# A change to a kernel

A Trainium2 kernel in raw Bass. Each change is traced through the code before it is run; then its result is given, and at the end why.

## The inputs

From the reference program:

~~~python
kernel_name = 'mk_decoder_postln_d2_seqx_r8_3e023a'
~~~

The reference program's inputs, by name, type and shape:

~~~text
x: float32 [4, 512, 128]
ctx_1024: float32 [4, 77, 128]
L0_attn_ln_gamma: float32 [128]
L0_attn_ln_beta: float32 [128]
L0_attn_Wq: float32 [128, 1024]
L0_attn_Wk: float32 [128, 1024]
L0_attn_Wv: float32 [128, 1024]
L0_attn_Wo: float32 [1024, 128]
L0_xattn_Wq: float32 [128, 1024]
L0_xattn_bq: float32 [1024]
L0_xattn_Wk: float32 [128, 1024]
L0_xattn_bk: float32 [1024]
L0_xattn_Wv: float32 [128, 1024]
L0_xattn_bv: float32 [1024]
L0_xattn_Wo: float32 [1024, 128]
L0_xattn_bo: float32 [128]
L0_xattn_ln_gamma: float32 [128]
L0_xattn_ln_beta: float32 [128]
L0_ffn_router_w: float32 [8, 128]
L0_ffn_w1: float32 [8, 512, 128]
L0_ffn_b1: float32 [8, 512]
L0_ffn_w2: float32 [8, 128, 512]
L0_ffn_b2: float32 [8, 128]
L1_attn_Wq: float32 [128, 1024]
L1_attn_Wk: float32 [128, 1024]
L1_attn_Wv: float32 [128, 1024]
L1_attn_Wg: float32 [128, 1024]
L1_attn_Wa: float32 [128, 16]
L1_attn_ba: float32 [16]
L1_attn_Wo: float32 [1024, 128]
L1_attn_gn_w: float32 [1024]
L1_attn_gn_b: float32 [1024]
L1_xattn_Wq: float32 [128, 512]
L1_xattn_Wk: float32 [128, 512]
L1_xattn_Wv: float32 [128, 512]
L1_xattn_Wo: float32 [512, 128]
L1_xattn_bo: float32 [128]
L1_ffn_Wr: float32 [128, 8]
L1_ffn_br: float32 [8]
L1_ffn_W1: float32 [8, 128, 256]
L1_ffn_b1: float32 [8, 256]
L1_ffn_W2: float32 [8, 256, 128]
L1_ffn_b2: float32 [8, 128]
~~~

## The kernel

This version passes the check below. Parts that the changes do not touch are left out, as marked.

~~~python
from contextlib import ExitStack
import concourse.bass as bass
from concourse import mybir
P = 128
ALU = mybir.AluOpType
ACT = mybir.ActivationFunctionType
AX = mybir.AxisListType.X
F32 = mybir.dt.float32
BF16 = mybir.dt.bfloat16
U32 = mybir.dt.uint32
F32R = mybir.dt.float32r
NB = 4
S = 512
NT = S // P
D = 128
DH = 64
C = 77
H = 16
NPAIR = H // 2
HX1 = 8
E = 8
FT0 = 4
FT1 = 2
EPS = 1e-5
UNITS = H * NT
# ... lines 26 to 35 stand in the diff
PW = H * C + P - C + 1
COLS = {}
_n = 0
for _name, _w in (("ln_g", 1), ("ln_b", 1), ("bq", 8), ("bk", 8), ("bv", 8), ("bo0", 1),
                  ("gn_w", 8), ("gn_b", 8), ("bo1", 1)):
    COLS[_name] = (_n, _n + _w)
    _n += _w
NCOLS = _n
# ... lines 44 to 51 stand in the diff
    with ExitStack() as ctx:
        def sb(name, shape, dt=F32):
            return ctx.enter_context(nc.sbuf_tensor(name, shape, dt))
        sems = {}
        def sem(name):
            if name not in sems:
                sems[name] = ctx.enter_context(nc.semaphore(name))
            return sems[name]
        bank = [ctx.enter_context(nc.psum_tensor(f"bank{i}", [P, S], F32)) for i in range(8)]
        x_all = sb("x_all", [P, NB * NT, D])
        xT_all = sb("xT_all", [P, NB, S])
        yT = sb("yT", [P, S])
        res = sb("res", [P, NT, D])
# ... lines 65 to 67 left out
        W0 = sb("W0", [P, 8192])
# ... lines 69 to 74 left out
        mask = sb("mask", [P, S], BF16)
        ident_b = sb("ident_b", [P, P], BF16)
        sel = sb("sel", [P, H], BF16)
# ... lines 78 to 81 left out
        rt = sb("rt", [P, 12, 4, 8])
        ri = sb("ri", [P, 4, 8], U32)
        work = sb("work", [P, WORK])
        gat = sb("gat", [P, 2 * NT * 2 * D])
        oh = sb("oh", [P, NB * NT * 2 * E])
        rk = sb("rk", [P, NB * NT * 2])
        ef = sb("ef", [P, NB * NT * 2])
# ... lines 89 to 100 stand in the diff
            return cols[:, COLS[name][0] + i:COLS[name][0] + i + 1]
        def const(name, src=cst, start=0):
            a, b = CONSTS[name]
            return src[:, a - start:b - start]
        ident = const("ident")
        upto = const("upto")
        after = const("after")
        block = const("block")
        iota = const("iota")
        def carve(at, n, count=1):
            return [work[:, at + i * n:at + (i + 1) * n] for i in range(count)], at + n * count
# ... lines 112 to 120 left out
        (kdB,), a = carve(0, NPAIR * NB * 2 * C)
        (vcB,), a = carve(a, NB * H * DH)
        (ptB,), a = carve(a, H * S)
        pB, a = carve(a, PW, 3)
        q_at = a = (max(a, end_a) + 7) // 8 * 8
        (qTB,), a = carve(a, NPAIR * S)
# ... lines 127 to 140 stand in the diff
        vD, a = carve(0, NT * S, 2)
        qTD, a = carve(a, S, 2)
        kTD, a = carve(a, S, 2)
# ... lines 144 to 163 left out
        def v3(ap, n):
            return ap.rearrange("p (n k) -> p n k", n=n)
        wqA, wkA, wvA, woA = (W0[:, i * 1024:(i + 1) * 1024] for i in range(4))
        wqB, wkB, wvB, woB = (W1[:, i * 1024:(i + 1) * 1024] for i in range(4))
        wM = [W0[:, i * WIDE:(i + 1) * WIDE] for i in range(NW)]
# ... lines 169 to 171 left out
        Q, K, V_, GATE = range(4)
        D_SPLITS = [(V_, 0), (Q, 0), (K, 0), (GATE, 0), (V_, 1), (Q, 1), (K, 1), (GATE, 1)]
        wqE, wkE, wvE, woE = (W0[:, i * 512:(i + 1) * 512] for i in range(4))
        ctxT = sb("ctxT", [P, NB * C])
        def out_w(ph):
            return {0: woA, 1: woB, 3: woD, 4: woE}[ph]
        def o_slot(w, p):
            if w // NB == 3:
                s = (8 * (w % NB) + p) % 12
                return OT[:, s, :] if s < 8 else oxD[s - 8]
# ... lines 182 to 194 stand in the diff
                if 0 <= k < 5:
                    for s in range(2 * k, 2 * k + 2):
                        tail(w0 + b, s)
        def tail_steps(w):
            if w // NB in (1, 4) and w % NB < NB - 1:
                return (0, 2, 4, 6, 8)
            return TAIL[(w + 1) // NB]
        V_STEPS = ((49, 51, 57, 59), (17, 19, 25, 27))
        def yn(w):
            return w if w < PC else w - NB
        def out_pieces(w):
            return 4 if w < NB - 1 else 1
        y_ready, yT_ready, yt_ready = sem("y_ready"), sem("yT_ready"), sem("yt_ready")
        x_ready, xTp_ready, xT_ready = sem("x_ready"), sem("xTp_ready"), sem("xT_ready")
        dve_chain, act_chain, pool_chain = sem("dve_chain"), sem("act_chain"), sem("pool_chain")
        dma_in = {k: sem("dma_" + k) for k in ("x0", "x", "small", "masks", "late", "woA",
                                               "A", "B", "D", "E", "zero", "out")}
        consts_ready = sem("consts_ready")
        def loaded(eng, what, n=1):
            eng.wait_ge(dma_in[what], 16 * n)
# ... lines 215 to 221 stand in the diff
            for name, value in ENDS[ph - 1]:
                eng.wait_ge(sem(name), value)
        def per_pair(a, m_, b):
            n = NT * m_["k"]
            return a[:, b * n:(b + 1) * n].rearrange("p (t k) -> p t k", t=NT)
# ... lines 227 to 229 left out
        def pair(m_, b, t, k):
            i = (b * NT + t) * m_["k"] + k
            return slice(i, i + 1)
        def gathered(m_, b, t, k):
            i = ((b % (4 // m_["k"])) * NT + t) * m_["k"] + k
            return gat[:, i * D:(i + 1) * D]
        owner = {}
        where = {}
# ... lines 238 to 251 left out
        def _(sp):
            sp.dma_start(x_all[:, 0:4, :], T["x"][0].rearrange("(t p) d -> p t d", p=P)).then_inc(dma_in["x0"], 16)
            for i, n in ((0, "L0_attn_Wq"), (2, "L0_attn_Wv")):
                sp.dma_start(W0[:, i * 1024:(i + 1) * 1024], T[n]).then_inc(dma_in["A"], 16)
            for b in range(1, NB):
                sp.dma_start(x_all[:, 4 * b:4 * b + 4, :], T["x"][b].rearrange("(t p) d -> p t d", p=P))\
                    .then_inc(dma_in["x"], 16)
            sp.dma_start(v3(woA, 8), T["L0_attn_Wo"].rearrange("(n p) d -> p n d", p=P)).then_inc(dma_in["woA"], 16)
            sp.dma_start(rows[:, :], T["rows"].partition_broadcast(P)).then_inc(dma_in["late"], 16)
            sp.dma_start(rw[:, :], T["narrow"]).then_inc(dma_in["late"], 16)
            sp.dma_start(ctxT[:, :], T["ctxT"]).then_inc(dma_in["B"], 16)
            for i, n in enumerate(("L0_xattn_Wq", "L0_xattn_Wk", "L0_xattn_Wv")):
                sp.dma_start(W1[:, i * 1024:(i + 1) * 1024], T[n]).then_inc(dma_in["B"], 16)
            sp.dma_start(v3(woB, 8), T["L0_xattn_Wo"].rearrange("(n p) d -> p n d", p=P)).then_inc(dma_in["B"], 16)
            sp.wait_ge(sem("zeroed"), 1)
            zeros = T["xs"].rearrange("(p n) d -> p (n d)", p=P)
            wide = XS_ROWS // P * D
# ... lines 269 to 289 stand in the diff
            sp.dma_start(v3(woD, 8), T["L1_attn_Wo"].rearrange("(n p) d -> p n d", p=P)).then_inc(dma_in["D"], 16)
            moe_weights(MOE[2])
            enter(sp, 3)
            for i, n in enumerate(("L1_xattn_Wq", "L1_xattn_Wk", "L1_xattn_Wv")):
                sp.dma_start(W0[:, i * 512:(i + 1) * 512], T[n]).then_inc(dma_in["E"], 16)
            sp.dma_start(v3(woE, 4), T["L1_xattn_Wo"].rearrange("(n p) d -> p n d", p=P)).then_inc(dma_in["E"], 16)
            moe_weights(MOE[5])
            for b in range(NB):
                sp.wait_ge(x_ready, PF + b + 1)
                sp.dma_start(T["out"][b].rearrange("(t p) d -> p t d", p=P), x_all[:, 4 * b:4 * b + 4, :])\
                    .then_inc(dma_in["out"], 16)
            sp.wait_ge(dma_in["out"], 16 * NB)
        @block_ctx.tensor
        def _(pe):
            mm = nc.tensor.matmul
            def tail(w, s, last=False):
                ph = w // NB
                at = tail_steps(w)
                k, pieces = s - at[0], out_pieces(w)
                if 0 <= k < pieces and ph in (0, 1, 3, 4):
# ... lines 310 to 316 left out
                    if k == pieces - 1:
                        m.then_inc(y_ready, 1)
                if s == at[1]:
                    pe.wait_ge(yT_ready, yn(w) + 1)
                    out = take_next(pe, ("yt", w), sem("sum_done"), yn(w) + 1)
# ... lines 322 to 471 left out
            def cross(ph):
                c = CROSS[ph]
                n, w0 = c["n"], c["w0"]
# ... lines 475 to 497 left out
            def moe_logits(m_, b):
                n, r = m_["n"], m_["r"]
                pe.wait_ge(xT_ready, m_["w0"] - NB + b + 1)
                out = take_next(pe, (n + "lg", b), sem("M_lg"), m_["b0"] + b + 1)
                for t in range(NT):
                    m = mm(out[:, t * E:(t + 1) * E], xT_all[:, b, t * P:(t + 1) * P], rw[:, r * E:(r + 1) * E],
                           start=True, stop=True)
                m.then_inc(sem("M_lgp"), 1)
            def moe_prefix(m_, b):
                pe.wait_ge(sem("M_oh"), m_["b0"] + b + 1)
                out = take_next(pe, (m_["n"] + "pre", b), sem("M_prer"), m_["b0"] + b + 1)
                n = NT * E
                mm(out[:, 0:n], upto, msum[:, :], start=True, stop=True)
                mm(out[:, n:2 * n], upto, msum[:, :], start=True, stop=False)
# ... lines 512 to 527 stand in the diff
                pe.wait_ge(sem("M_h"), J + 1)
                out = take(pe, 3 + J % 2, sem("M_y"), J + 1)
                for f in range(ft):
                    m = mm(out[:, 0:D], hTM[J % 3][:, f * P:(f + 1) * P], wM[J % NW][:, (ft + f) * P:(ft + f + 1) * P],
                           start=(f == 0), stop=(f == ft - 1))
# ... lines 533 to 553 stand in the diff
                for t in range(NT):
                    m = mm(out[:, t * H:(t + 1) * H], xT_all[:, b, t * P:(t + 1) * P], rw[:, 16:32], start=True, stop=True)
                m.then_inc(sem("d_al"), 1)
            def d_sums(b):
# ... lines 558 to 564 left out
                mm(out[:, 64:128], after, spD[3], start=True, stop=True).then_inc(sem("d_lcp"), 1)
# ... lines 566 to 569 left out
            def d_v(b, hf, t):
# ... lines 571 to 573 left out
                r, at = slice(t * P, (t + 1) * P), V_ * 1024 + hf * S
                mm(out[:, :], xh_D[b % 2][:, r], wD_high[:, at:at + S], start=True, stop=False)
                mm(out[:, :], xl_D[b % 2][:, r], wD_high[:, at:at + S], start=False, stop=False)
                mm(out[:, :], xh_D[b % 2][:, r], W1_low[:, at:at + S], start=False, stop=True).then_inc(sem("d_vp"), 1)
# ... lines 578 to 625 left out
            def d_out(g):
# ... lines 627 to 631 left out
                for c in range(NT):
# ... lines 633 to 635 left out
                    for hh in range(2):
                        at = hh * S + c * P
# ... lines 638 to 641 left out
            def d_mean(k, i):
                pe.wait_ge(sem("d_gs"), 2 * k + i + 1)
                out = take_next(pe, ("d_gn", 2 * k + i), sem("d_gr"), 2 * k + i + 1)
                src = gnD[0][:, 4 * (k % 2):4 * (k % 2) + 4] if i == 0 else gnD[2][:, 0:4]
# ... lines 646 to 705 left out
        def _(act):
            A = nc.scalar.activation
            chain = [0]
            def link(ins):
                chain[0] += 1
                ins.then_inc(act_chain, 1)
                act.wait_ge(act_chain, chain[0])
            def tail(w, s):
                ph, b = w // NB, w % NB
                at = tail_steps(w)
                if s == at[0] + out_pieces(w) - 1:
                    act.wait_ge(y_ready, yn(w) + 1)
                    if w:
                        act.wait_ge(yt_ready, yn(w))
                    src = where["y", w]
                    if ph in (1, 4):
                        A(yT[:, :], src[:, :], ACT.Identity, bias=col("bo0" if ph == 1 else "bo1")).then_inc(yT_ready, 1)
                    else:
                        A(yT[:, :], src[:, :], ACT.Copy).then_inc(yT_ready, 1)
                if s == at[4]:
                    keep_xT(w)
# ... lines 727 to 813 left out
            def cross_q(c, b):
# ... lines 815 to 817 left out
                for p in range(np_):
                    k = np_ * b + p
                    act.wait_ge(sem(n + "_qp"), k + 1)
                    src = where[n + "q", k][:, :]
# ... lines 822 to 833 left out
            def cross_o(c, b):
                n, np_ = c["n"], c["np"]
                act.wait_ge(y_ready, yn(c["w0"]) + b)
                for p in range(np_):
                    k = np_ * b + p
                    act.wait_ge(sem(n + "_pv"), k + 1)
                    src = where[n + "o", k][:, :]
# ... lines 841 to 856 left out
            def cross(ph):
                c = CROSS[ph]
                n, w0 = c["n"], c["w0"]
# ... lines 860 to 881 left out
            def moe_exp(m_, b):
                n = m_["n"]
                act.wait_ge(sem("M_d"), m_["b0"] + b + 1)
                if n == "C":
                    A(lnv[:, 4, :], lnv[:, 3, :], ACT.Exp).then_inc(sem("M_e"), 1)
                else:
                    A(rt[:, 2, :, :], rt[:, 1, :, :], ACT.Exp).then_inc(sem("M_e"), 1)
# ... lines 889 to 908 stand in the diff
                link(A(spD[2], spD[1], ACT.Exp, scale=-1.0))
                A(spD[2], spD[2], ACT.Ln, bias=1.0).then_inc(sem("d_ln"), 1)
            def d_kdec(b):
# ... lines 912 to 914 left out
                A(kdecD[b % 2], lcD[b % 2][:, 64:128], ACT.Exp, scale=-1.0).then_inc(sem("d_kdec"), 1)
            def d_v(b, hf, t):
# ... lines 917 to 920 left out
                A(v3(vD[hf], NT)[:, t, :], where["d_v", n][:, :], ACT.Copy).then_inc(sem("d_vs"), 1)
            def d_decays(g):
# ... lines 923 to 927 left out
                A(elD[g % 3], bank[0][:, :], ACT.Exp, scale=-1.0).then_inc(sem("d_el"), 1)
# ... lines 929 to 939 left out
            def d_tanh(g, i):
                src = where["d_p", g, i][:, :]
# ... lines 942 to 1014 left out
        def _(dve):
            V = nc.vector
            chain = [0]
            def link(ins):
                chain[0] += 1
                ins.then_inc(dve_chain, 1)
                dve.wait_ge(dve_chain, chain[0])
            def ln_stats(src):
                for t in range(NT):
                    i = V.bn_stats(bn[:, t, :], src[:, t, :])
                link(i)
                for t in range(NT):
                    i = V.bn_aggr(mv[:, t, :], bn[:, t, :])
                link(i)
                link(V.tensor_scalar(lnv[:, 0, :], mv[:, :, 1], EPS, None, ALU.add))
# ... lines 1030 to 1036 left out
            def ln_rstd():
                rsqrt(lnv[:, 0, :], lnv[:, 2, :], lnv[:, 1, :])
            def ln_apply(src, dst, rstd=True):
                if rstd:
                    ln_rstd()
                for t in range(NT):
                    i = V.tensor_scalar(dst[:, t, :], src[:, t, :], mv[:, t, 0:1], lnv[:, 1, t:t + 1],
                                        ALU.subtract, ALU.mult)
                return i
            def tail(w, s):
                ph, b = w // NB, w % NB
                at = tail_steps(w)
                x = x_all[:, 4 * b:4 * b + 4, :]
                if s == at[1]:
                    dve.wait_ge(yt_ready, yn(w) + 1)
                    V.tensor_tensor(res[:, :, :], x, v3(where["yt", w][:, :], NT), ALU.add).then_inc(sem("sum_done"), 1)
                    if not spread_norm(w):
                        dve.wait_ge(sem("sum_done"), yn(w) + 1)
                        ln_stats(res)
                if spread_norm(w):
                    if s == at[1] + 1:
                        dve.wait_ge(sem("sum_done"), yn(w) + 1)
# ... lines 1059 to 1065 stand in the diff
                        ln_apply(res, res).then_inc(sem("B_own"), 1)
                    if s == at[3]:
                        dve.wait_ge(sem("B_sum2"), b + 1)
                        ln_stats(res)
                        ln_apply(res, x).then_inc(x_ready, 1)
                elif s == at[2]:
                    ln_apply(res, x).then_inc(x_ready, 1)
            def split_rows(src, n, dst, read):
                link(V.tensor_copy(dst[0:n, :], src))
                V.tensor_tensor(spl_r[0:n, :], src, dst[0:n, :], ALU.subtract).then_inc(sem(read[0]), 1)
# ... lines 1076 to 1093 left out
            ln_apply(x_all[:, 0:4, :], v3(xn, NT)).then_inc(sem("a_xn"), 1)
# ... lines 1095 to 1097 left out
            V.tensor_copy(sel[:, :], const("sel", masks_in, NKEPT))
            V.tensor_copy(mask[:, :], const("mask", masks_in, NKEPT)).then_inc(consts_ready, 1)
# ... lines 1100 to 1118 left out
            def cross_k(c):
# ... lines 1120 to 1122 left out
                for p in range(c["np"]):
                    dve.wait_ge(sem(n + "_kp"), p + 1)
                    src = where[n + "k", p]
# ... lines 1126 to 1157 left out
            def cross(ph):
                c = CROSS[ph]
                n, w0 = c["n"], c["w0"]
# ... lines 1161 to 1185 left out
            def moe_route1(m_, b):
# ... lines 1187 to 1189 left out
                src = v3(where[n + "lg", b][:, 0:4 * E], 4)
                if n == "C":
                    V.tensor_copy(lg, src).then_inc(sem("M_lg"), 1)
                    dve.wait_ge(sem("M_lg"), m_["b0"] + b + 1)
# ... lines 1194 to 1203 left out
                    V.tensor_tensor(lg, src, br, ALU.add).then_inc(sem("M_lg"), 1)
                    dve.wait_ge(sem("M_lg"), m_["b0"] + b + 1)
                    link(V.tensor_reduce(rt[:, 3, :, 0], lg, AX, ALU.max))
                    V.tensor_tensor(rt[:, 1, :, :], lg, bc(rt[:, 3, :, 0:1]), ALU.subtract).then_inc(sem("M_d"), 1)
            def moe_chosen(m_, b):
                K = m_["k"]
# ... lines 1210 to 1218 left out
            def moe_route2(m_, b):
                dve.wait_ge(sem("M_e"), m_["b0"] + b + 1)
# ... lines 1221 to 1238 left out
            def moe_rank(m_, b):
                K, n = m_["k"], NT * E
                dve.wait_ge(sem("M_pre"), m_["b0"] + b + 1)
                src = where[m_["n"] + "pre", b]
# ... lines 1243 to 1321 stand in the diff
                dve.wait_ge(x_ready, m_["w0"] + b)
                dve.wait_ge(sem(f"M_g{b}"), 16 * NT * 2 + 16 * NT * (m_["b0"] // NB))
                for k in range(m_["k"]):
                    for t in range(NT):
                        i = V.scalar_tensor_tensor(out=res[:, t, :], in0=gathered(m_, b, t, k), scalar=w[:, t, k:k + 1],
                                                   in1=(res if k else x)[:, t, :], op0=ALU.mult, op1=ALU.add)
                    if k == m_["k"] - 1:
                        i.then_inc(sem("M_cb"), 1)
                        dve.wait_ge(sem("M_cb"), m_["b0"] + b + 1)
                    else:
                        link(i)
                ln_stats(res)
                ln_apply(res, x).then_inc(x_ready, 1)
            def d_split_x(b):
                dve.wait_ge(xT_ready, PC + b + 1)
# ... lines 1337 to 1343 left out
            def d_z(b):
                dve.wait_ge(sem("d_al"), b + 1)
                ba = rows[:, ROWS["ba"][0]:ROWS["ba"][1]].unsqueeze(1).to_broadcast([P, NT, H])
                V.tensor_tensor(v3(spD[0], NT), v3(where["d_al", b][:, 0:64], NT), ba, ALU.add).then_inc(sem("d_z"), 1)
# ... lines 1348 to 1507 left out
        def _(pool):
            G = nc.gpsimd
            chain = [0]
            def link(ins):
                chain[0] += 1
# ... lines 1513 to 1519 stand in the diff
                    .then_inc(sem("a_n"), 1)
            def tail(w, s):
                b = w % NB
                if w // NB == 1 and s == tail_steps(w)[2]:
                    pool.wait_ge(sem("B_own"), b + 1)
                    g, bb = (rows[:, ROWS[k][0]:ROWS[k][1]].unsqueeze(1).to_broadcast([P, NT, D]) for k in ("xg", "xb"))
                    link(G.tensor_tensor(res[:, :, :], res[:, :, :], g, ALU.mult))
                    link(G.tensor_tensor(res[:, :, :], res[:, :, :], bb, ALU.add))
                    G.tensor_tensor(res[:, :, :], res[:, :, :], x_all[:, 4 * b:4 * b + 4, :], ALU.add)\
                        .then_inc(sem("B_sum2"), 1)
            def cross(ph):
# ... lines 1531 to 1539 left out
                G.memset(kd[DH:P, 0:c["np"], :, 0, :], 0.0).then_inc(sem(n + "_zero"), 1)
                if ph == 1:
                    enter(pool, ph)
                G.memset(vcB[DH:P, :], 0.0).then_inc(sem(n + "_zero"), 1)
# ... lines 1544 to 1547 left out
                hs = 2 * c["np"]
                for u in range(NB * NT + 3):
                    if 1 <= u < NB * NT + 1:
                        pool.wait_ge(sem(n + "_r"), u)
                        i = (u - 1) % 3
                        p = v3(pB[i][:, 0:hs * C], hs)
# ... lines 1554 to 1598 stand in the diff
                for i in range(2):
                    z = G.memset(stD[i], 0.0)
                z.then_inc(sem("d_zero"), 1)
# ... lines 1602 to 1608 stand in the diff
                    G.tensor_tensor(qeD[g % 3], qTD[g % 2], elD[g % 3], ALU.mult).then_inc(sem("d_qe"), 1)
            cross(1)
            moe(2)
# ... lines 1612 to 1614 left out
def kernel(**inputs):
# ... lines 1616 to 1618 left out
    I = {k: np.asarray(v) for k, v in inputs.items()}
# ... lines 1620 to 1631 left out
        return np.concatenate([a, b, c, np.broadcast_to(b2, (P, E, D))], axis=2)
# ... lines 1633 to 1639 left out
    arrays["narrow"] = np.concatenate([I["L0_ffn_router_w"].T, I["L1_ffn_Wr"], I["L1_attn_Wa"]], axis=1)
    i = np.arange(P)
    c = np.zeros((P, NCONSTS), np.float32)
    c[:, 0:128] = np.eye(P)
    c[:, 128:256] = i[:, None] <= i[None, :]
    c[:, 256:384] = i[:, None] > i[None, :]
# ... lines 1646 to 1653 stand in the diff
    arrays["consts"] = c
    nc = bacc.Bacc("TRN2", target_bir_lowering=False, num_devices=1)
    T = {}
    feed = {}
    for k, a in arrays.items():
        a = np.ascontiguousarray(a)
# ... lines 1660 to 1666 stand in the diff
    return r.results[0]["out_0"]
~~~

## The check

Each version is built for the chip and then run in the instruction-level simulator with its race detector on. The run must end, and the outputs must be finite and agree with the reference within bounds. A version can fail by a data race, a semaphore race, a deadlock, NaN or inf, wrong values, a read of memory that it has not written, or a refusal by the build. The simulator fills memory that was never written with NaN and refuses most reads of bytes that still belong to an earlier tile. The race detector takes semaphore waits and drains, with what follows from them, as order. Queue order serves between TensorE's matmuls and transposes, except in the row-tile case below; on another engine it does not order a compute instruction's write after an earlier compute instruction's read, whatever the distance. It also counts as data races, when nothing orders them, two engines on one PSUM bank and 32-partition quadrant, reads included; two matmuls from different row tiles of one tiling mode into one bank and quadrant; and two Pool instructions in which different Q7 cores both read or both write the same 16 partitions, the cores being counted from each operand's start partition. A wait on an engine's compute instruction covers its earlier compute instructions. Most reads of SBUF or PSUM bytes last written under another tensor's name are refused, padding included.

## Change 1, to the kernel above

~~~diff
--- before.py
+++ after.py
@@ -26,10 +26,14 @@
 PB, PC, PD, PE_, PF = 4, 8, 12, 16, 20
 WORKS = 24
 WORK = 25376
-CAP = 2048
-TILES0 = (2 * NB * S + E * (P - 1)) // P
-TILES1 = (NB * S + E * (P - 1)) // P
-XS_ROWS = (E - 1) * CAP + TILES0 * P
+NG = 3
+CAPS = (NG * S, (NB - NG) * S)
+def tile_bound(k):
+    return [(k * c + E * (P - 1)) // P for c in CAPS]
+TILES0, TILES1 = tile_bound(2), tile_bound(1)
+XS_AT = (0, (E - 1) * CAPS[0] + TILES0[0] * P)
+XS_ROWS = XS_AT[1] + (E - 1) * CAPS[1] + TILES0[1] * P
+NX = 6
 NW = 7
 WIDE = FT0 * 2 * P + FT0 + P
 WIDE1 = FT1 * 2 * P + FT1 + P
@@ -44,8 +48,7 @@
 ROWS = {"xg": (0, 128), "xb": (128, 256), "ba": (256, 272), "br": (272, 280)}
 NROWS = 280
 CONSTS = {"ident": (0, 128), "upto": (128, 256), "after": (256, 384), "block": (384, 512), "iota": (512, 520),
-          "tri": (520, 584), "tile": (584, 584 + TILES0), "slot": (584 + TILES0, 584 + 2 * TILES0),
-          "sel": (662, 678), "mask": (678, 1190)}
+          "tri": (520, 584), "tile": (584, 615), "slot0": (615, 646), "slot1": (646, 661), "sel": (662, 678), "mask": (678, 1190)}
 NCONSTS = 1190
 NKEPT = 662
 def decoder(nc, T):
@@ -89,12 +92,12 @@
         wk = sb("wk", [P, NB * NT * 2])
         s1 = sb("s1", [P, NB * NT * 2], U32)
         s2 = sb("s2", [P, NB * NT * 2], U32)
-        run = sb("run", [P, (NB * NT + 1) * E])
+        run = sb("run", [P, (NB * NT + 2) * E])
         msum = sb("msum", [P, NT * E])
         am = sb("am", [P, NT * E])
         tm = sb("tm", [P, NT * 2 * E])
-        em = sb("em", [P, TILES0], mybir.dt.int32)
-        xi = sb("xi", [P, TILES0], U32)
+        em = sb("em", [P, sum(TILES0)], mybir.dt.int32)
+        xi = sb("xi", [P, sum(TILES0)], U32)
         ctu = sb("ctu", [P, E], U32)
         HALF = (slice(0, DH), slice(DH, P))
         def col(name, i=0):
@@ -127,14 +130,14 @@
         statB, a = carve(a, 16, 6)
         assert a <= WORK, a
         masks_in = work[:, end_a + 8:end_a + 8 + NCONSTS - NKEPT]
-        xgM, a = carve(q_at, D, 3)
-        xTM, a = carve(a, P, 2)
+        xgM, a = carve(q_at, D, NX)
+        xTM, a = carve(a, P, 3)
         hTM, a = carve(a, FT0 * P, 3)
         yM, a = carve(a, D, 3)
-        (cmp1,), a = carve(a, TILES0 * E)
-        (cmp2,), a = carve(a, TILES0 * E)
-        (tm2,), a = carve(a, NB * NT * 2 * E)
-        (ej, bj, row), a = carve(a, TILES0 + 1, 3)
+        (cmp1,), a = carve(a, TILES0[0] * E)
+        (cmp2,), a = carve(a, TILES0[0] * E)
+        (tm2,), a = carve(a, NG * NT * 2 * E)
+        (ej, bj, row), a = carve(a, TILES0[0] + 1, 3)
         (s2f,), a = carve(a, NB * NT * 2)
         (cf, cum, b8), a = carve(a, E, 3)
         assert a <= q_at + NPAIR * S, a
@@ -182,13 +185,21 @@
             return OT[:, p, :]
         CROSS = {1: dict(n="B", w0=PB, np=NPAIR, wq=wqB, wk=wkB, wv=wvB, bias=True),
                  4: dict(n="E", w0=PE_, np=HX1 // 2, wq=wqE, wk=wkE, wv=wvE, bias=False)}
-        MOE = {2: dict(n="C", w0=PC, ft=FT0, k=2, tiles=TILES0, j0=0, b0=0, r=0, func=ACT.Gelu, w="wC", wide=WIDE),
-               5: dict(n="F", w0=PF, ft=FT1, k=1, tiles=TILES1, j0=TILES0, b0=NB, r=1, func=ACT.Relu, w="wF",
+        MOE = {2: dict(n="C", w0=PC, ft=FT0, k=2, tiles=TILES0, j0=0, b0=0, g0=0, r=0, func=ACT.Gelu, w="wC", wide=WIDE),
+               5: dict(n="F", w0=PF, ft=FT1, k=1, tiles=TILES1, j0=sum(TILES0), b0=NB, g0=2, r=1, func=ACT.Relu, w="wF",
                        wide=WIDE1)}
-        TAIL = {0: (11, 16, 19, 19, 26), 1: (1, 3, 4, 5, 11), 2: (0, 1, 2, 3, 4), 3: (6, 7, 8, 8, 9),
-                4: (1, 3, 4, 5, 8), 5: (0, 1, 2, 2, 3)}
+        STEPS = {2: (13, 14, 15, 16, 17, 18, 19), 5: (7, 8, 9, 11, 12, 13, 14)}
+        POOL_STEPS = {2: (8, 21, 41), 5: (0, 15, 99)}
+        def group(b):
+            return b // NG
+        def run_at(b):
+            return ((NT * b + b // NG) * E)
+        def last_tile(m_, g):
+            return m_["j0"] + sum(m_["tiles"][:g + 1])
+        TAIL = {0: (11, 16, 19, 19, 26), 1: (1, 3, 4, 5, 11), 2: (0, 1, 5, 8, 12), 3: (6, 7, 8, 8, 9),
+                4: (1, 3, 4, 5, 8), 5: (0, 1, 4, 4, 6)}
         def spread_norm(w):
-            return (w + 1) // NB == 0
+            return (w + 1) // NB in (0, 2, 5)
         def cross_tail(tail, w0, u):
             for b in range(NB - 1):
                 k = u - 4 * b - 6
@@ -215,7 +226,7 @@
         DMA_COUNT = {"x": 3, "small": 2, "late": 2, "A": 3, "B": 5, "D": 5, "E": 4, "zero": 10}
         ENDS = {0: [("a_pv", 32), ("a_o", 32)],
                 1: [("B_s", 16)],
-                2: [(f"M_ys{i}", 16 * len(range(i, TILES0, 3))) for i in range(3)],
+                2: [(f"M_ys{i}", 16 * len(range(i, sum(TILES0), 3))) for i in range(3)],
                 3: [("y_ready", 11), ("d_og", 32)],
                 4: [("E_s", 16)]}
         def enter(eng, ph):
@@ -269,21 +280,25 @@
             for i in range(0, wide, 2048):
                 n = min(2048, wide - i)
                 sp.dma_start(zeros[:, i:i + n], gat[:, 0:n]).then_inc(dma_in["zero"], 16)
-            def moe_put(J):
+            def moe_put(m_, j):
+                J = m_["j0"] + j
                 sp.wait_ge(sem("M_y"), J + 1)
-                j = J % TILES0
                 sp.dma_start(T["ys"][j * P:(j + 1) * P, :], yM[J % 3]).then_inc(sem(f"M_ys{J % 3}"), 16)
             def moe_weights(m_):
-                sp.wait_ge(sem("M_map"), m_["b0"] // NB + 1)
-                for j in range(m_["tiles"]):
+                n = sum(m_["tiles"])
+                for j in range(n):
                     J = m_["j0"] + j
+                    if j == 0:
+                        sp.wait_ge(sem("M_map"), m_["g0"] + 1)
+                    if j == m_["tiles"][0]:
+                        sp.wait_ge(sem("M_map"), m_["g0"] + 2)
                     e = sp.value_load(em[0:1, j:j + 1], min_val=0, max_val=E - 1)
                     if j >= NW:
-                        moe_put(J - NW)
+                        moe_put(m_, j - NW)
                     sp.dma_start(wM[J % NW][:, 0:m_["wide"]], T[m_["w"]][:, bass.ds(e, 1), :])\
                         .then_inc(sem(f"M_w{J % NW}"), 16)
-                for j in range(m_["tiles"] - NW, m_["tiles"]):
-                    moe_put(m_["j0"] + j)
+                for j in range(n - NW, n):
+                    moe_put(m_, j)
             sp.wait_ge(y_ready, 8)
             for i, n in enumerate(("L1_attn_Wq", "L1_attn_Wk", "L1_attn_Wv", "L1_attn_Wg")):
                 sp.dma_start(W1[:, i * 1024:(i + 1) * 1024], T[n]).then_inc(dma_in["D"], 16)
@@ -512,16 +527,16 @@
                 mm(out[:, n:2 * n], after, msum[:, :], start=False, stop=True).then_inc(sem("M_pre"), 1)
             def moe_turn(m_, j):
                 J = m_["j0"] + j
-                pe.wait_ge(sem(f"M_x{J % 3}"), 16 * (J // 3 + 1))
+                pe.wait_ge(sem(f"M_x{J % NX}"), 16 * (J // NX + 1))
                 out = take_next(pe, ("moe_x", J), sem("M_xT"), J + 1)
-                nc.tensor.transpose(out[:, 0:P], xgM[J % 3], ident).then_inc(sem("M_xtp"), 1)
+                nc.tensor.transpose(out[:, 0:P], xgM[J % NX], ident).then_inc(sem("M_xtp"), 1)
             def moe_h(m_, j):
                 J = m_["j0"] + j
                 pe.wait_ge(sem(f"M_w{J % NW}"), 16 * (J // NW + 1))
                 pe.wait_ge(sem("M_xT"), J + 1)
                 out = take(pe, J % 3, sem("M_h"), J + 1)
                 for f in range(m_["ft"]):
-                    m = mm(out[:, f * P:(f + 1) * P], wM[J % NW][:, f * P:(f + 1) * P], xTM[J % 2], start=True, stop=True)
+                    m = mm(out[:, f * P:(f + 1) * P], wM[J % NW][:, f * P:(f + 1) * P], xTM[J % 3], start=True, stop=True)
                 m.then_inc(sem("M_hp"), 1)
             def moe_y(m_, j):
                 J, ft = m_["j0"] + j, m_["ft"]
@@ -533,21 +548,23 @@
                 m.then_inc(sem("M_yp"), 1)
             def moe(ph):
                 m_ = MOE[ph]
+                w, at = m_["w0"] - 1, STEPS[ph]
                 moe_logits(m_, 2)
-                tail(m_["w0"] - 1, 0)
                 moe_prefix(m_, 2)
-                for s in range(1, 5):
-                    tail(m_["w0"] - 1, s)
-                moe_logits(m_, 3)
-                moe_prefix(m_, 3)
-                n = m_["tiles"]
-                for j in range(n + 3):
+                tail(w, 0)
+                n = sum(m_["tiles"])
+                for j in range(n + 4):
                     if j < n:
                         moe_turn(m_, j)
-                    if 1 <= j <= n:
-                        moe_h(m_, j - 1)
-                    if j >= 3:
-                        moe_y(m_, j - 3)
+                    tail(w, j + 1)
+                    if j == at[0]:
+                        moe_logits(m_, 3)
+                    if j == at[3]:
+                        moe_prefix(m_, 3)
+                    if 2 <= j < n + 2:
+                        moe_h(m_, j - 2)
+                    if j >= 4:
+                        moe_y(m_, j - 4)
             def d_alpha(b):
                 pe.wait_ge(xT_ready, PC + b + 1)
                 out = take_next(pe, ("d_al", b), sem("d_z"), b + 1)
@@ -889,20 +906,25 @@
             def moe(ph):
                 m_ = MOE[ph]
                 ft = m_["ft"]
+                w, at = m_["w0"] - 1, STEPS[ph]
                 moe_exp(m_, 2)
-                for s in range(5):
-                    tail(m_["w0"] - 1, s)
-                moe_exp(m_, 3)
+                tail(w, 0)
                 enter(act, ph)
-                for j in range(m_["tiles"]):
-                    J = m_["j0"] + j
+                n = sum(m_["tiles"])
+                for j in range(n + 2):
+                    tail(w, j + 1)
+                    if j == at[1]:
+                        moe_exp(m_, 3)
+                    if j < 2:
+                        continue
+                    J = m_["j0"] + j - 2
                     act.wait_ge(sem("M_hp"), J + 1)
                     if J >= 3:
                         act.wait_ge(sem("M_yp"), J - 2)
                     for f in range(ft):
-                        at = 2 * ft * P + f
+                        to = 2 * ft * P + f
                         i = A(hTM[J % 3][:, f * P:(f + 1) * P], bank[J % 3][:, f * P:(f + 1) * P], m_["func"],
-                              bias=wM[J % NW][:, at:at + 1])
+                              bias=wM[J % NW][:, to:to + 1])
                     i.then_inc(sem("M_h"), 1)
             def d_softplus(b):
                 act.wait_ge(sem("d_az"), b + 1)
@@ -1059,7 +1081,16 @@
                         ln_stats(res)
                     if s == at[1] + 2:
                         ln_rstd()
-                    if s == at[2]:
+                    if s == at[2] and ph != 1:
+                        ln_apply(res, x, rstd=False).then_inc(x_ready, 1)
+                    if s == at[2] and ph == 1:
+                        ln_apply(res, res, rstd=False).then_inc(sem("B_own"), 1)
+                    if ph == 1 and s == at[3]:
+                        dve.wait_ge(sem("B_sum2"), b + 1)
+                        ln_stats(res)
+                    if ph == 1 and s == at[3] + 1:
+                        ln_rstd()
+                    if ph == 1 and s == at[3] + 2:
                         ln_apply(res, x, rstd=False).then_inc(x_ready, 1)
                 elif ph == 1:
                     if s == at[2]:
@@ -1243,79 +1274,95 @@
                 if b == 0:
                     dve.wait_ge(sem("zeroed"), 2)
                 for t in range(NT):
-                    at = (NT * b + t) * E
+                    at = run_at(b) + t * E
                     link(V.tensor_tensor(run[:, at + E:at + 2 * E], run[:, at:at + E], src[:, n + t * E:n + (t + 1) * E], ALU.add))
-                V.tensor_tensor(am[:, :], src[:, 0:n], run[:, b * n:(b + 1) * n], ALU.add).then_inc(sem("M_prer"), 1)
+                V.tensor_tensor(am[:, :], src[:, 0:n], run[:, run_at(b):run_at(b) + n], ALU.add).then_inc(sem("M_prer"), 1)
                 dve.wait_ge(sem("M_prer"), m_["b0"] + b + 1)
                 own = tm[:, 0:n * K].rearrange("p (t k e) -> p t k e", t=NT, k=K)
                 link(V.tensor_tensor(own, one_hot(m_, b), v3(am[:, :], NT).unsqueeze(2).to_broadcast([P, NT, K, E]), ALU.mult))
                 link(V.tensor_reduce(per_pair(rk, m_, b), own, AX, ALU.add))
                 to = tm[:, 0:NT * K].rearrange("p (t k) -> p t k", t=NT)
-                link(V.scalar_tensor_tensor(out=to, in0=per_pair(ef, m_, b), scalar=float(CAP), in1=per_pair(rk, m_, b),
+                link(V.scalar_tensor_tensor(out=to, in0=per_pair(ef, m_, b), scalar=float(CAPS[group(b)]), in1=per_pair(rk, m_, b),
                                             op0=ALU.mult, op1=ALU.add))
-                V.tensor_scalar(per_pair(s1, m_, b), to, -1.0, None, ALU.add).then_inc(sem("M_idx"), 1)
-            def moe_map(m_):
-                K, n = m_["k"], m_["tiles"]
-                link(V.tensor_scalar(ctu[:, :], run[:, NB * NT * E:], float(P - 1), None, ALU.add))
+                V.tensor_scalar(per_pair(s1, m_, b), to, XS_AT[group(b)] - 1.0, None, ALU.add).then_inc(sem("M_idx"), 1)
+            def moe_map(m_, g):
+                n = m_["tiles"][g]
+                j0 = g * m_["tiles"][0]
+                total = run_at(NG * (g + 1)) - E if g == 0 else run_at(NB)
+                link(V.tensor_scalar(ctu[:, :], run[:, total:total + E], float(P - 1), None, ALU.add))
                 link(V.tensor_scalar(ctu[:, :], ctu[:, :], 7, None, ALU.logical_shift_right))
                 link(V.tensor_copy(cf, ctu[:, :]))
                 t88 = tm2[:, 0:E * E].rearrange("p (i j) -> p i j", i=E)
                 link(V.tensor_tensor(t88, cf.unsqueeze(1).to_broadcast([P, E, E]), v3(const("tri"), E), ALU.mult))
                 link(V.tensor_reduce(cum, t88, AX, ALU.add))
-                past = v3(cmp1, TILES0)[:, 0:n, 0:E - 1]
-                count = v3(cmp2, TILES0)[:, 0:n, 0:E - 1]
+                past = v3(cmp1, TILES0[0])[:, 0:n, 0:E - 1]
+                count = v3(cmp2, TILES0[0])[:, 0:n, 0:E - 1]
                 shape = [P, n, E - 1]
                 link(V.tensor_tensor(past, cum[:, 0:E - 1].unsqueeze(1).to_broadcast(shape),
                                      const("tile")[:, 0:n].unsqueeze(2).to_broadcast(shape), ALU.is_le))
                 link(V.tensor_reduce(ej[:, 0:n], past, AX, ALU.add))
-                V.tensor_copy(em[:, 0:n], ej[:, 0:n]).then_inc(sem("M_map"), 1)
+                V.tensor_copy(em[:, j0:j0 + n], ej[:, 0:n]).then_inc(sem("M_map"), 1)
                 link(V.tensor_tensor(count, past, cf[:, 0:E - 1].unsqueeze(1).to_broadcast(shape), ALU.mult))
                 link(V.tensor_reduce(bj[:, 0:n], count, AX, ALU.add))
-                link(V.scalar_tensor_tensor(out=row[:, 0:n], in0=ej[:, 0:n], scalar=float(CAP // P), in1=bj[:, 0:n],
+                link(V.scalar_tensor_tensor(out=row[:, 0:n], in0=ej[:, 0:n], scalar=float(CAPS[g] // P), in1=bj[:, 0:n],
                                             op0=ALU.mult, op1=ALU.subtract))
-                V.scalar_tensor_tensor(out=xi[:, 0:n], in0=row[:, 0:n], scalar=float(P), in1=const("slot")[:, 0:n],
+                V.scalar_tensor_tensor(out=xi[:, j0:j0 + n], in0=row[:, 0:n], scalar=float(P), in1=const(f"slot{g}")[:, 0:n],
                                        op0=ALU.mult, op1=ALU.add).then_inc(sem("M_xi"), 1)
+            def moe_places(m_, g):
+                K = m_["k"]
+                first = g * NG * NT * K
+                every = (NB - NG if g else NG) * NT * K
                 link(V.tensor_tensor(b8, cum, cf, ALU.subtract))
-                every = NB * NT * K
                 own = v3(tm2[:, 0:every * E], every)
-                link(V.tensor_tensor(own, v3(oh[:, 0:every * E], every), b8.unsqueeze(1).to_broadcast([P, every, E]), ALU.mult))
+                link(V.tensor_tensor(own, v3(oh[:, first * E:(first + every) * E], every),
+                                     b8.unsqueeze(1).to_broadcast([P, every, E]), ALU.mult))
                 link(V.tensor_reduce(s2f[:, 0:every], own, AX, ALU.add))
-                link(V.scalar_tensor_tensor(out=s2f[:, 0:every], in0=s2f[:, 0:every], scalar=float(P), in1=rk[:, 0:every],
-                                            op0=ALU.mult, op1=ALU.add))
-                V.tensor_scalar(s2[:, 0:every], s2f[:, 0:every], -1.0, None, ALU.add).then_inc(sem("M_gi"), 1)
+                link(V.scalar_tensor_tensor(out=s2f[:, 0:every], in0=s2f[:, 0:every], scalar=float(P),
+                                            in1=rk[:, first:first + every], op0=ALU.mult, op1=ALU.add))
+                V.tensor_scalar(s2[:, first:first + every], s2f[:, 0:every], g * m_["tiles"][0] * P - 1.0, None, ALU.add)\
+                    .then_inc(sem("M_gi"), 1)
             def moe(ph):
                 m_ = MOE[ph]
-                n, ft = m_["tiles"], m_["ft"]
+                w, at = m_["w0"] - 1, STEPS[ph]
+                n, ft = sum(m_["tiles"]), m_["ft"]
                 moe_rank(m_, 1)
                 moe_route1(m_, 2)
                 moe_route2(m_, 2)
-                for s in range(3):
-                    tail(m_["w0"] - 1, s)
                 moe_rank(m_, 2)
-                for s in range(3, 5):
-                    tail(m_["w0"] - 1, s)
-                moe_route1(m_, 3)
-                moe_route2(m_, 3)
-                moe_rank(m_, 3)
                 enter(dve, ph)
-                moe_map(m_)
-                for j in range(n + 3):
+                moe_map(m_, 0)
+                moe_places(m_, 0)
+                for j in range(n + 4):
                     J = m_["j0"] + j
                     if j < n:
                         dve.wait_ge(sem("M_xtp"), J + 1)
-                        if J >= 2:
-                            dve.wait_ge(sem("M_hp"), J - 1)
-                        V.tensor_copy(xTM[J % 2], where["moe_x", J][:, 0:P]).then_inc(sem("M_xT"), 1)
-                    if j >= 3:
-                        i = J - 3
-                        at = 2 * ft * P + ft
+                        if J >= 3:
+                            dve.wait_ge(sem("M_hp"), J - 2)
+                        V.tensor_copy(xTM[J % 3], where["moe_x", J][:, 0:P]).then_inc(sem("M_xT"), 1)
+                    if j >= 4:
+                        i = J - 4
+                        to = 2 * ft * P + ft
                         dve.wait_ge(sem("M_yp"), i + 1)
                         if i >= 3:
                             dve.wait_ge(sem(f"M_ys{i % 3}"), 16 * (i // 3))
-                        V.tensor_tensor(yM[i % 3], bank[3 + i % 2][:, 0:D], wM[i % NW][:, at:at + D], ALU.add)\
+                        V.tensor_tensor(yM[i % 3], bank[3 + i % 2][:, 0:D], wM[i % NW][:, to:to + D], ALU.add)\
                             .then_inc(sem("M_y"), 1)
-                for b in range(1 if ph == 2 else NB):
-                    close_x(m_, b)
+                    tail(w, j + 1)
+                    if j == at[1]:
+                        moe_route1(m_, 3)
+                    if j == at[2]:
+                        moe_route2(m_, 3)
+                    if j == at[4]:
+                        moe_rank(m_, 3)
+                    if j == at[5]:
+                        moe_map(m_, 1)
+                    if j == at[6]:
+                        moe_places(m_, 1)
+                    if ph == 2 and j == n:
+                        close_x(m_, 0)
+                if ph == 5:
+                    for b in range(NB):
+                        close_x(m_, b)
             def close_x(m_, b):
                 x = x_all[:, 4 * b:4 * b + 4, :]
                 w = per_pair(wk, m_, b)
@@ -1513,7 +1560,8 @@
                 ins.then_inc(pool_chain, 1)
                 pool.wait_ge(pool_chain, chain[0])
             G.memset(gat[:, :], 0.0).then_inc(sem("zeroed"), 1)
-            G.memset(run[:, 0:E], 0.0).then_inc(sem("zeroed"), 1)
+            G.memset(run[:, run_at(0):run_at(0) + E], 0.0)
+            G.memset(run[:, run_at(NG):run_at(NG) + E], 0.0).then_inc(sem("zeroed"), 1)
             for u in range(NB * UNITS):
                 pool.wait_ge(sem("a_r"), u + 1)
                 G.tensor_tensor(pA[u % 5], pA[u % 5], rsum[1][:, u % 8:u % 8 + 1].to_broadcast([P, S]), ALU.mult)\
@@ -1554,45 +1602,62 @@
                         G.tensor_tensor(p, p, statB[3 + i][:, 0:hs].unsqueeze(2).to_broadcast([P, hs, C]), ALU.mult)\
                             .then_inc(sem(n + "_n"), 1)
                     cross_tail(tail, c["w0"], u)
-                    if u == 15:
-                        moe_scatter(MOE[ph + 1], 0)
-            def moe_scatter(m_, b):
-                pool.wait_ge(sem("M_idx"), m_["b0"] + b + 1)
-                if m_["b0"] + b == 0:
+                    if 15 <= u < 19:
+                        moe_scatter(MOE[ph + 1], 0, u - 15)
+            def moe_scatter(m_, b, t):
+                if t == 0:
+                    pool.wait_ge(sem("M_idx"), m_["b0"] + b + 1)
+                if m_["b0"] + b + t == 0:
                     loaded(pool, "zero", DMA_COUNT["zero"])
-                for t in range(NT):
-                    for k in range(m_["k"]):
-                        G.indirect_dma_start(T["xs"], bass.IndirectOffsetOnAxis(s1[:, pair(m_, b, t, k)], 0),
-                                             x_all[:, 4 * b + t, :], None).then_inc(sem("M_sc"), 16)
-            def moe_gather(m_, b):
-                if b >= 4 // m_["k"]:
-                    pool.wait_ge(sem("M_cb"), m_["b0"] + b - 1)
-                for t in range(NT):
-                    for k in range(m_["k"]):
-                        G.indirect_dma_start(gathered(m_, b, t, k), None, T["ys"],
-                                             bass.IndirectOffsetOnAxis(s2[:, pair(m_, b, t, k)], 0))\
-                            .then_inc(sem(f"M_g{b}"), 16)
+                for k in range(m_["k"]):
+                    G.indirect_dma_start(T["xs"], bass.IndirectOffsetOnAxis(s1[:, pair(m_, b, t, k)], 0),
+                                         x_all[:, 4 * b + t, :], None).then_inc(sem("M_sc"), 16)
+            def moe_gather(m_, b, t):
+                if t == 0:
+                    g = group(b)
+                    pool.wait_ge(sem("M_gi"), m_["g0"] + g + 1)
+                    for i in range(3):
+                        pool.wait_ge(sem(f"M_ys{i}"), 16 * len(range(i, last_tile(m_, g), 3)))
+                    if b >= 4 // m_["k"]:
+                        pool.wait_ge(sem("M_cb"), m_["b0"] + b - 1)
+                for k in range(m_["k"]):
+                    G.indirect_dma_start(gathered(m_, b, t, k), None, T["ys"],
+                                         bass.IndirectOffsetOnAxis(s2[:, pair(m_, b, t, k)], 0))\
+                        .then_inc(sem(f"M_g{b}"), 16)
             def moe(ph):
                 m_ = MOE[ph]
-                moe_scatter(m_, 1)
-                for s in range(5):
-                    tail(m_["w0"] - 1, s)
-                moe_scatter(m_, 2)
-                moe_scatter(m_, 3)
+                own, put, get = POOL_STEPS[ph]
+                K, done = m_["k"], 2 * NB * NT * (m_["b0"] // NB)
+                for b in (1, 2):
+                    for t in range(NT):
+                        moe_scatter(m_, b, t)
                 enter(pool, ph)
-                pool.wait_ge(sem("M_xi"), m_["b0"] // NB + 1)
-                pool.wait_ge(sem("M_sc"), 16 * NB * NT * (2 + m_["b0"] // NB))
-                for j in range(m_["tiles"]):
+                n = sum(m_["tiles"])
+                for j in range(n):
                     J = m_["j0"] + j
-                    if J >= 3:
-                        pool.wait_ge(sem("M_xtp"), J - 2)
-                    G.indirect_dma_start(xgM[J % 3], None, T["xs"], bass.IndirectOffsetOnAxis(xi[:, j:j + 1], 0))\
-                        .then_inc(sem(f"M_x{J % 3}"), 16)
-                pool.wait_ge(sem("M_gi"), m_["b0"] // NB + 1)
-                for i in range(3):
-                    pool.wait_ge(sem(f"M_ys{i}"), 16 * len(range(i, m_["j0"] + m_["tiles"], 3)))
-                for b in range(2 if ph == 2 else NB):
-                    moe_gather(m_, b)
+                    if j == 0:
+                        pool.wait_ge(sem("M_xi"), m_["g0"] + 1)
+                        pool.wait_ge(sem("M_sc"), 16 * (done + NG * NT * K))
+                    if j == m_["tiles"][0]:
+                        pool.wait_ge(sem("M_xi"), m_["g0"] + 2)
+                        pool.wait_ge(sem("M_sc"), 16 * (done + NB * NT * K))
+                    if J >= NX:
+                        pool.wait_ge(sem("M_xtp"), J - NX + 1)
+                    G.indirect_dma_start(xgM[J % NX], None, T["xs"], bass.IndirectOffsetOnAxis(xi[:, j:j + 1], 0))\
+                        .then_inc(sem(f"M_x{J % NX}"), 16)
+                    if j == own:
+                        tail(m_["w0"] - 1, tail_steps(m_["w0"] - 1)[2])
+                    if put <= j < put + NT:
+                        moe_scatter(m_, 3, j - put)
+                    if get <= j < get + NT:
+                        moe_gather(m_, 0, j - get)
+                if ph == 2:
+                    for t in range(NT):
+                        moe_gather(m_, 1, t)
+                else:
+                    for b in range(NB):
+                        for t in range(NT):
+                            moe_gather(m_, b, t)
             def phase_d():
                 enter(pool, 3)
                 G.memset(lselD, 0.0)
@@ -1602,7 +1667,8 @@
                 for g in range(32):
                     pool.wait_ge(sem("d_silu"), 2 * g + 1)
                     if g in (1, 5):
-                        moe_gather(MOE[2], 2 + g // 5)
+                        for t in range(NT):
+                            moe_gather(MOE[2], 2 + g // 5, t)
                     pool.wait_ge(sem("d_el"), g + 1)
                     if g >= 3:
                         pool.wait_ge(sem("d_pv"), g - 2)
@@ -1646,8 +1712,10 @@
     c[:, 384:512] = (i[:, None] // DH == i[None, :] // DH) * (1.0 / DH)
     c[:, 512:520] = np.arange(E)
     c[:, 520:584] = (np.arange(E)[None, :] <= np.arange(E)[:, None]).reshape(1, E * E)
-    c[:, 584:584 + TILES0] = np.arange(TILES0)
-    c[:, 584 + TILES0:584 + 2 * TILES0] = P * np.arange(TILES0)[None, :] + i[:, None]
+    c[:, 584:615] = np.arange(TILES0[0])
+    for g in range(2):
+        a, b = CONSTS[f"slot{g}"]
+        c[:, a:b] = XS_AT[g] + P * np.arange(b - a)[None, :] + i[:, None]
     for h in range(H):
         c[[h, 32 + h, 64 + h], CONSTS["sel"][0] + h] = 1.0
     c[:, CONSTS["mask"][0]:CONSTS["mask"][1]] = np.tile((i[:, None] > i[None, :]) * 1e30, (1, NT))
@@ -1660,7 +1728,7 @@
         feed[f"in_{k}"] = a
         T[k] = nc.dram_tensor(f"in_{k}", a.shape, mybir.dt.from_np(a.dtype), kind="ExternalInput").ap()
     T["xs"] = nc.dram_tensor("xs", (XS_ROWS, D), F32, kind="Internal").ap()
-    T["ys"] = nc.dram_tensor("ys", (TILES0 * P, D), F32, kind="Internal").ap()
+    T["ys"] = nc.dram_tensor("ys", (sum(TILES0) * P, D), F32, kind="Internal").ap()
     T["out"] = nc.dram_tensor("out_0", (NB, S, D), F32, kind="ExternalOutput").ap()
     decoder(nc, T)
     r = run_bass_kernel_spmd(nc, [feed], core_ids=[0])
~~~

### Trace

1. Hunks in order.
- Constants: `CAPS`=(1536,512), `TILES0`=[31,15], `TILES1`=[19,11]; `XS_AT[1]`=10752+3968=14720; `XS_ROWS`=14720+3584+1920=20224; `NX`=6.
- `CONSTS`: tile 31 wide, slot0 31, slot1 15, ending at 661.
- Buffers: `run` 18E, `em`/`xi` 46 columns; carve of `xgM` (6), `xTM` (3), `tm2`.
- `MOE`, `STEPS`, `POOL_STEPS`, `TAIL[2]`, `TAIL[5]`, `spread_norm`, `ENDS[2]`.
- SP: `moe_put`, `moe_weights`, a second `M_map` wait.
- PE: `M_x` by `NX`, `xTM[J % 3]`, tail, logits and prefix moved into the tile loop.
- ACT: tail and `moe_exp(m_, 3)` moved into its loop.
- DVE: spread norm for phase 1; `moe_rank`, `moe_map(g)`, `moe_places(g)`, new loop.
- Pool: two memsets of `run`, scatter/gather per t, gather of b=0 inside the loop; phase D gather.
- Host: slot constants, `ys` of 46*128 rows.

2. Do the sizes fit? The zero fill is 20224/128*128=20224 columns, ten pieces of at most 2048, matching `"zero": 10`. The carve from `q_at` is 768+384+1536+384+248+248+192+96+32+24=3912, under 4096. `tm2` holds 192; `t88` uses 64 and `own` uses 24*8=192. `hTM` and `yM` are unchanged. All fit.

3. Does `run` count per group? `run_at` gives 0, 4E, 8E, 13E. b=2 writes through columns 12E:13E, and `moe_map(0)` reads `run_at(3)-E`=12E. b=3 starts at 13E, which the second memset zeroes, and ends at 17E=`run_at(4)`. The increment sits on the second memset, and a wait on it covers the first; `dve.wait_ge(sem("zeroed"), 2)` precedes the first use. Neither base is overwritten, so phase F reuses both.

4. Row arithmetic. The last unused tile of group 0 has expert 7 and a row at most 7*1536+30*128+127, below 14720, so group 0 never reads group 1's rows. One expert can get at most 1536 tokens in group 0, because a token's two experts differ; that is exactly the cap. Group 1 gets at most 512. The places add g*31*128-1 (F: 19*128), matching `ys` rows j*P. The slots carry `XS_AT[g]`. The values agree.

5. Scatter count. Pool issues b=1,2 before the loop, and b=0 came in `cross` at u=15..18 (the last u is 18). At j=0 it waits 16*24, with exactly 24 issued. b=3 goes at j=21..24, and j=31 waits 16*32. For F: done=32, put=15..18, second group at j=19. No later scatter can fill an earlier wait.

6. `xgM`: J≥6 waits `M_xtp` J-5, so the transpose of J-6 is finished; each `M_x` semaphore has one DMA in flight. J=46: 46%6=4, seven earlier uses, wait 16*8. `xTM`: J waits `M_hp` J-2, so h of J-3 is done. Both rings hold.

7. `M_ys`. The Pool gather of b=0 waits 16*11, 16*10, 16*10 for 31 tiles. Could the put of tile 33 fill in for tile 30? DVE's i=33 waits `M_ys0`≥16*11 before writing `yM`, so put 33 is issued only after 30 landed. No semaphore race follows.

8. DRAM overlap is new: puts of tiles 31 and up run beside the gather of b=0, and the scatter of b=3 beside tile gathers. By steps 4 and 7 the rows are disjoint. The passing code already runs many unordered scatters into one `xs`, which a whole-tensor reading would have flagged against each other; that suggests rows are compared, though it is not proof for a put on SP against a gather on Pool. A small risk stays.

9. Tail for w=7: steps (0,1,5,8,12). DVE at j=0 adds, s=2 stats, s=3 rstd, s=5 (j=4) writes `B_own`, s=8 (j=7) waits `B_sum2`, s=9 rstd, s=10 (j=9) `x_ready`. Pool supplies `B_sum2` at j==8, having issued gathers through J=8; its own waits reach `M_xtp` 3 and `B_own`. DVE at j=7 needs only J≤7. No cycle between these two.

10. Where does PE wait for `x_ready`? Those lines are left out. At `at[3]`=8 (j=7) it would hang: DVE reaches `x_ready` only after `M_xtp` 10, and PE would not have issued turns 8 and 9. At `at[4]`=12 (j=11) it works, with ACT's `keep_xT` at that step. The printed tables lean to `at[4]`: `at[3]` equals `at[2]` in the entries for phases 0, 3 and 5, and the new `at[4]` values lie two steps behind `x_ready` (10 to 12, 4 to 6). The printed uses of the tail's `at[3]` are all in the phase-1 norm.

11. On that basis, the loop for b=3: PE j=13 logits wait `xT_ready` 8 from ACT j=11, which needs `M_hp` 9 (PE j=10). DVE j=14 `moe_route1` needs `M_yp` 11 (PE j=14), itself needing `M_h` 11 (ACT j=12). ACT j=14 `moe_exp` needs `M_d` from DVE j=14. DVE j=15 `moe_route2` needs `M_e`. PE j=16 prefix needs `M_oh` from DVE j=14. DVE j=17 rank, 18 map, 19 places. Pool j=21 and SP j=31 wait later still. In F, x is ready at j=3, xT at j=5, logits at j=7, rank at j=12, Pool put at j=15. No cycle.

12. The bank picker is not shown. With rings of two or three, turn 15 or 16 waits `M_lg` of DVE j=14 and turn 18 or 19 waits `M_prer` of DVE j=17. Each is behind PE in the step order, so both close.

13. End of C: Pool j=41 waits for 31 tiles. SP puts tile 30 at weight j=37, after DVE j=34; turns through 40 have their gathers issued. DVE j=46 `close_x(m_, 0)` waits `M_g0` 16*8, issued at j=41..44. This runs through.

14. DVE hazards: `s2f` is read by the unlinked `M_gi` instruction and rewritten by `moe_places(1)`. Links in the tail and `moe_map(1)` stand between, and a wait on a later instruction covers it. `mv` is rewritten at s=8 after `B_sum2`, which follows `B_own`. `lnv` rows 0..2 belong to the norm, ended at j=9; route work begins at j=14. `x_all` b=0 is rewritten long after its scatter was counted. The Trainium skill warns in its Vector engine page that same-engine order alone does not make a dependent read safe; here a semaphore stands in each case.

15. Weighing: no fault is established on the printed lines. The main exposure is PE's hidden `x_ready` step (a hang), then the detector's view of `ys` (a race). The riskiest new access is the early gather of b=0, closed by `16 * len(range(i, last_tile(m_, g), 3))`. The forecast is a pass.

Verdict before the run: it passes the check (chance of passing: 75 in 100).

### Result

The version failed with a data race.

~~~text
RaceCondition: Single-core race (core 0)
WRITE(W0) without proper synchronization with prior op READ(W0) which is PE instruction #4564, but this WRITE is only synchronized with PE instructions through #4563. The current op is SDMA packets on HWDGE queue of SP (qSPDynamicHW) engines 0,1,2,3,4,5,6,7,8,9,10,11,12,13,14,15 (#129 on engine 0).
Prior Instruction I-8609 :  PE Matmult wait:S[M_lg]>=7 out=[dt.float32@bank7_set:[[512, 128], [1, 512]]] in=[dt.float32@OT_set:[[4096, 128], [1, 512]], dt.float32@W0_set+1536:[[8192, 128], [1, 128]]] start_tensor_calc=True stop_tensor_calc=False tile_size=(128, 128) tile_position=(0, 0) 
Current Instruction I-898 :  SP DMACopy out=[dt.float32@W0_set+1156:[[8192, 128], [1, 642]], R64[SP_bcreg0_lo:SP_bcreg0_hi]] in=[dt.float32@in_wF_set:R[SP_tmp_896][[5136, 128], [1, 642]], R64[SP_bcreg0_lo:SP_bcreg0_hi]] queue=qSPDynamicHW mode=Copy oob_is_err=True cce_op=AluOpType.bypass single_packet=False ant_dge_precooked=True  update:S[M_w1]+=16
~~~

## Trying a fix

The write is SP's load of `wF` at W0+1156, 642 columns: `wM[1]`, updating `M_w1`, so J=50, j=4 of phase F. The prior read is PE #4564, waiting `M_lg`>=7: the first output matmul of `tail(19, 0)`, on `woE` = W0[1536:2048]. Columns 1536:1798 are shared. Change 1 moved `moe_map(m_, 0)` ahead of batch 3's tail. `M_map`>=3 therefore follows `M_pre` of batch 2 (likely #4563), which PE now issues before the output product, but not that product itself. With j below `NW`, no put adds order. SP must wait until `woE` is read: `yn(19)+1` is 16, so `y_ready`>=16 before `moe_weights(MOE[5])`. Moving the map back behind batch 3's tail would undo the overlap. Phase C is already covered: `woB` lies in W1, and SP waits `y_ready`>=8 before those weights. Other printed `woE` overlaps need no separate repair.

~~~diff
--- before.py
+++ after.py
@@ -309,4 +309,5 @@
                 sp.dma_start(W0[:, i * 512:(i + 1) * 512], T[n]).then_inc(dma_in["E"], 16)
             sp.dma_start(v3(woE, 4), T["L1_xattn_Wo"].rearrange("(n p) d -> p n d", p=P)).then_inc(dma_in["E"], 16)
+            sp.wait_ge(y_ready, 16)
             moe_weights(MOE[5])
             for b in range(NB):
~~~

The sixteenth `y_ready` increment is on the last output matmul of w=19, so the wait covers every read of `woE`, and all phase F weight loads follow it. PE reaches that matmul before its tile loop, needing no phase F weight, so no cycle arises. No count or space changes. The run got as far as phase F's loads, which speaks for phase C; a later hidden race or the `ys` overlap remains possible. A pass is likely. Chance of passing: 83 in 100.

The patched version passed the check.

The pass confirms that `sp.wait_ge(y_ready, 16)` closes the reported race and that no fault the check can see lay behind it; the patched version was not run on a chip. It cures the fault, with slightly more order than needed: loads j=0 to 3 touch no part of `woE`, yet now wait for the output product as well; the later tail steps are not waited for. The wait could stand inside `moe_weights`, before j=4 of phase F.

## Why change 1 failed

A load into a reused buffer must follow the last read of every view it overlaps, and a wait gives only the order behind its own increment. Before the change, `moe_map(m_)` came after `moe_rank(m_, 3)`, whose `M_pre` PE issued after all tail steps, so `M_map` implied by transitivity that the output weights had been read. On a chip the hazard is real: the Trainium skill's page "Trainium Architecture — The Big Picture" names unsynchronised concurrent access to the same memory as one.

The trace in hindsight. No step tested the `W0` writes against the weights of the phase before. Step 1 listed "a second `M_map` wait", steps 7 and 13 followed SP's puts, and step 11 followed SP only for deadlock. What went unchecked was whether the first `M_map` still came after phase 4's last use of `W0`.

The printed code was enough: the carve of `woE`, the slot size `WIDE`, the moved PE and DVE lines, and `ENDS[4]`, which holds only `E_s`. Checking only phase C would miss the fault, because the output weights of the phase before it lie in `W1`.

Step 15 found no fault established on the printed lines, though they did hold one. The hang that it ranked first, from step 10, did not occur: the patched version ran to the end. Nor did the detector report the `ys` accesses of step 8 in that run.

To carry over. When a change lets a semaphore that gates weight prefetch fire earlier, list each buffer slot the prefetch writes, which earlier phase's views alias it, and whether the new release still follows their last read, in every phase that shares the code.
